# Causal attention, layer normalization and top-one expert feed-forward with residuals

A Trainium2 kernel in Tile, and a series of changes to it. Each change is traced through the code, then its result is given.

The figures in these notes take `B` = 8, `S` = 1024, `D` = 512 and `E` = 8, so `T0` = 48, `EARLY` = 41, `NTILE` = (41, 30) and `NU` = 10. The main loop walks 32 groups of four heads in ten units each: TensorE computes scores, values and projections, ScalarE the exponentials, GpSimd the causal masks, and VectorE the score minima, PSUM evacuations and normalizations. `later` and `pieces` are Python queues of closures that slip normalization and the two `route` passes, which sort tokens into expert tiles, between those units and, for the second `route` and the last normalizations, between the passes of the last loop. The last loop multiplies each 128-token tile gathered from `x1` by its expert's weights out of `big`, normalizes it and scatters it to `out`. Under `tc.manual_schedule()` the order of the code is the order on each engine, semaphores are derived from tile accesses, and three `ps_s` slots, one `bank` tile and one `pv` tile share the eight PSUM banks.

## The inputs

The reference program's inputs, by name, type and shape:

~~~text
L0_attn_x: float32 [8, 1024, 512]
L0_attn_W_Q: float32 [512, 512]
L0_attn_W_K: float32 [512, 512]
L0_attn_W_V: float32 [512, 512]
L0_attn_W_O: float32 [512, 512]
L0_ffn_router_w: float32 [8, 512]
L0_ffn_router_b: float32 [8]
L0_ffn_expert_w: float32 [8, 512, 512]
L0_ffn_expert_b: float32 [8, 512]
~~~

## The kernel

This version passes the check below.

~~~python
import math
from contextlib import ExitStack
import concourse.bass as bass
import concourse.tile as tile
from concourse import mybir
from concourse._compat import with_exitstack
from concourse.masks import make_identity
F32 = mybir.dt.float32
BF16 = mybir.dt.bfloat16
I32 = mybir.dt.int32
AF = mybir.ActivationFunctionType
ALU = mybir.AluOpType
AX = mybir.AxisListType
PSUM = bass.MemoryType.PSUM
DRAM = bass.MemoryType.DRAM
P = 128
HD = 32
LATE = 2
EPS = 1e-5
MASKED = -1e30
@with_exitstack
def attn_moe_kernel(ctx: ExitStack, tc: tile.TileContext, x, xT, wqT, wkT, wvT, woT, rwT, rb, ewT, eb, out):
    nc = tc.nc
    B, S, D = x.shape
    E = rwT.shape[1]
    NH = D // HD
    NK = D // P
    HG = P // HD
    NQT = S // P
    TT = B * NQT
    T0 = TT - LATE * NQT
    EARLY = -(-(T0 * P - E * (P - 1)) // P)
    LEFT = T0 - EARLY
    T1 = LATE * NQT + LEFT
    TOKS = (T0, T1)
    NTILE = (EARLY, (T1 * P + E * (P - 1)) // P)
    SLOTS = (T0, NTILE[1])
    NTOK = B * S
    scale = 1.0 / math.sqrt(HD)
    const = ctx.enter_context(tc.tile_pool(name="const", bufs=1))
    dram = ctx.enter_context(tc.tile_pool(name="dram", bufs=1, space=DRAM))
    ps_s = ctx.enter_context(tc.tile_pool(name="ps_s", bufs=3, space=PSUM))
    ps_1 = ctx.enter_context(tc.tile_pool(name="ps_1", bufs=1, space=PSUM))
    ps_v = ctx.enter_context(tc.tile_pool(name="ps_v", bufs=1, space=PSUM))
    def bank(name):
        return ps_1.tile([P, 512], F32, tag="bank", name=name)
    ident = const.tile([P, P], F32, name="ident")
    make_identity(nc, ident)
    ident_b = const.tile([P, P], BF16, name="ident_b")
    make_identity(nc, ident_b)
    before = const.tile([P, P], F32, name="before")
    nc.gpsimd.memset(before, 1.0)
    nc.gpsimd.affine_select(
        out=before, in_=before, compare_op=ALU.is_gt, fill=0.0, base=0,
        pattern=[[1, P]], channel_multiplier=-1,
    )
    ones = const.tile([P, P], F32, name="ones")
    nc.gpsimd.memset(ones, 1.0)
    eps = const.tile([P, 1], F32, name="eps")
    nc.gpsimd.memset(eps, EPS)
    rev_i = const.tile([P, E], I32, name="rev_i")
    nc.gpsimd.iota(rev_i, pattern=[[-1, E]], base=E, channel_multiplier=0)
    rev = const.tile([P, E], F32, name="rev")
    nc.vector.tensor_copy(rev, rev_i)
    first_i = const.tile([P, max(NTILE)], I32, name="first_i")
    nc.gpsimd.iota(first_i, pattern=[[P, max(NTILE)]], base=0, channel_multiplier=0)
    first = const.tile([P, max(NTILE)], F32, name="first")
    nc.vector.tensor_copy(first, first_i)
    count_i = const.tile([P, P], I32, name="count_i")
    nc.gpsimd.iota(count_i, pattern=[[1, P]], base=0, channel_multiplier=0)
    count_b = const.tile([P, P], BF16, name="count_b")
    nc.vector.tensor_copy(count_b, count_i)
    nc.gpsimd.iota(count_i[:, 0:1], pattern=[[0, 1]], base=0, channel_multiplier=1)
    own_p = const.tile([P, 1], F32, name="own_p")
    nc.vector.tensor_copy(own_p, count_i[:, 0:1])
    rw_sb = const.tile([P, NK, E], F32, name="rw_sb")
    nc.scalar.dma_start(out=rw_sb, in_=rwT.rearrange("(k p) e -> p k e", p=P))
    rb_sb = const.tile([P, E], F32, name="rb_sb")
    nc.scalar.dma_start(out=rb_sb, in_=rb.to_broadcast([P, E]))
    logits = const.tile([P, TT, E], F32, name="logits")
    big = const.tile([P, E, NK, D], F32, name="big")
    x1 = dram.tile([NTOK, D], F32, name="x1")
    route_p = ctx.enter_context(tc.tile_pool(name="route", bufs=1))
    FIELDS = 6
    rec = [None] * 2
    weight = [None] * 2
    gat = [None] * 2
    sca = [None] * 2
    exp_of = [None] * 2
    def tile3(name, shape, dt=F32):
        return route_p.tile(shape, dt, tag=name, name=name)
    def route(s):
        v = {}
        nt, own = TOKS[s], (T0, LATE * NQT)[s]
        sh, sho, sht = [P, nt, E], [P, own, E], [P, NTILE[s], E]
        lg = logits[:, s * T0 : s * T0 + own, :]
        at = lambda name: tile3(name, [P, T0, E])[:, :nt, :]
        values = tile3(f"r_values{s}", [P, nt, FIELDS], BF16)
        GROUP = 4
        def weights():
            v["top"] = top = tile3("r_top", [P, T0])[:, :own]
            nc.vector.tensor_reduce(top, lg, AX.X, ALU.max)
            v["pr"] = pr = at("r_a")[:, :own]
            nc.vector.tensor_tensor(pr, lg, top.unsqueeze(2).to_broadcast(sho), ALU.subtract)
            nc.scalar.activation(pr, pr, AF.Exp)
        def records_of_tokens():
            top, pr = v["top"], v["pr"]
            den = tile3("r_den", [P, T0])[:, :own]
            nc.vector.tensor_reduce(den, pr, AX.X, ALU.add)
            nc.vector.reciprocal(den, den)
            nc.vector.tensor_tensor(pr, pr, den.unsqueeze(2).to_broadcast(sho), ALU.mult)
            nc.vector.tensor_reduce(top, pr, AX.X, ALU.max)
            nc.vector.tensor_scalar_add(values[:, :own, 0], count_b[:, s * T0 : s * T0 + own], 1.0)
            nc.vector.tensor_copy(values[:, :own, 1], own_p.to_broadcast([P, own]))
            part = tile3("r_part", [P, T0])[:, :own]
            nc.vector.tensor_copy(part, top)
            for i in range(3):
                nc.vector.tensor_copy(values[:, :own, 3 + i], part)
                if i < 2:
                    nc.vector.tensor_tensor(part, part, values[:, :own, 3 + i], ALU.subtract)
            if s:
                nc.vector.tensor_copy(
                    values[:, own:, :], rec[0][:, :, EARLY:].rearrange("p f t -> p t f")
                )
        def expert_of_token():
            top, pr = v["top"], v["pr"]
            oh = at("r_b")[:, :own]
            nc.vector.tensor_tensor(oh, pr, top.unsqueeze(2).to_broadcast(sho), ALU.is_equal)
            nc.vector.tensor_tensor(oh, oh, rev.unsqueeze(1).to_broadcast(sho), ALU.mult)
            nc.vector.tensor_reduce(values[:, :own, 2], oh, AX.X, ALU.max)
        def one_hot():
            v["hot"] = hot = at("r_hot")
            nc.vector.tensor_tensor(
                hot, rev.unsqueeze(1).to_broadcast(sh), values[:, :, 2].unsqueeze(2).to_broadcast(sh),
                ALU.is_equal,
            )
        def count(name, which):
            n = nt * E
            ps = bank(f"{name}_ps_{s}")
            nc.tensor.matmul(
                ps[:, :n], lhsT=which, rhs=v["hot"].rearrange("p t e -> p (t e)"), start=True, stop=True
            )
            v[name] = at(f"r_{name}")
            nc.vector.tensor_copy(v[name].rearrange("p t e -> p (t e)"), ps[:, :n])
        def running_sum(step, src, dst):
            src, dst = v[src], at(dst)
            nc.vector.tensor_copy(dst[:, :step, :], src[:, :step, :])
            nc.vector.tensor_tensor(dst[:, step:, :], src[:, step:, :], src[:, : nt - step, :], ALU.add)
            v["src"] = dst
        steps, src = [], "each"
        for i in range(math.ceil(math.log2(nt))):
            steps.append(lambda step=2**i, src=src, dst=("r_a", "r_b")[i % 2]: running_sum(step, src, dst))
            src = "src"
        def less(name, a):
            b = tile3(name, [P, E])
            nc.vector.memset(b[:, 0:1], 0.0)
            nc.vector.tensor_copy(b[:, 1:], a[:, : E - 1])
            return b
        def sum_up(a):
            for e in range(1, E):
                nc.vector.tensor_tensor(a[:, e : e + 1], a[:, e : e + 1], a[:, e - 1 : e], ALU.add)
        def ends():
            cnt_i = tile3("r_cnt_i", [P, E], I32)
            nc.vector.tensor_scalar_add(cnt_i, v["src"][:, nt - 1, :], float(P - 1 if s else 0))
            nc.vector.tensor_scalar(
                cnt_i, cnt_i, 7, 7, ALU.logical_shift_right, ALU.logical_shift_left
            )
            v["end"] = end = tile3(f"r_end{s}", [P, E])
            nc.vector.tensor_copy(end, cnt_i)
            sum_up(end)
            if not s:
                nc.vector.tensor_scalar_min(end, end, float(EARLY * P))
            v["base"] = less("r_base", end)
        def left_over():
            v["full"] = full = tile3("r_full", [P, E])
            nc.vector.tensor_tensor(full, v["end"], v["base"], ALU.subtract)
            past = tile3("r_past", [P, E])
            nc.vector.tensor_tensor(past, v["src"][:, nt - 1, :], full, ALU.subtract)
            sum_up(past)
            v["skip"] = skip = less("r_skip", past)
            nc.vector.tensor_tensor(skip, skip, v["end"], ALU.subtract)
            nc.vector.tensor_scalar_add(skip, skip, float(EARLY * P))
        def place():
            pos = v["src"]
            nc.vector.tensor_tensor(pos, pos, v["each"], ALU.subtract)
            nc.vector.tensor_tensor(pos, pos, v["rank"], ALU.add)
        def place_left_over():
            pos, over = v["src"], v["each"]
            nc.vector.tensor_tensor(over, pos, v["full"].unsqueeze(1).to_broadcast(sh), ALU.is_ge)
            nc.vector.tensor_tensor(over, over, v["skip"].unsqueeze(1).to_broadcast(sh), ALU.mult)
            nc.vector.tensor_tensor(pos, pos, over, ALU.add)
        def slot_of_each():
            pos = v["src"]
            nc.vector.tensor_tensor(pos, pos, v["base"].unsqueeze(1).to_broadcast(sh), ALU.add)
            nc.vector.tensor_tensor(pos, pos, v["hot"], ALU.mult)
            slot = tile3("r_slot", [P, T0])[:, :nt]
            nc.vector.tensor_reduce(slot, pos, AX.X, ALU.add)
            both = tile3("r_both", [P, 2, T0], I32)[:, :, :nt]
            nc.vector.tensor_copy(both[:, 1], slot)
            nc.vector.tensor_scalar(both[:, 0], both[:, 1], 7, None, ALU.logical_shift_right)
            nc.vector.tensor_scalar(both[:, 1], both[:, 1], P - 1, None, ALU.bitwise_and)
            v["at"] = at_b = tile3("r_at", [P, 2, T0], BF16)[:, :, :nt]
            nc.vector.tensor_copy(at_b, both)
        def places(t0):
            n = min(GROUP, nt - t0)
            shp, sht = [P, n, P], [P, n, SLOTS[s]]
            name = ("r_a", "r_b")[t0 // GROUP % 2]
            v["in_tile"] = in_tile = tile3(name, [P, GROUP, P], BF16)[:, :n]
            nc.vector.tensor_tensor(
                in_tile, count_b.unsqueeze(1).to_broadcast(shp),
                v["at"][:, 1, t0 : t0 + n].unsqueeze(2).to_broadcast(shp), ALU.is_equal,
            )
            v["tile"] = tile = tile3("r_hot", [P, GROUP, max(SLOTS)], BF16)[:, :n, : SLOTS[s]]
            nc.vector.tensor_tensor(
                tile, count_b[:, : SLOTS[s]].unsqueeze(1).to_broadcast(sht),
                v["at"][:, 0, t0 : t0 + n].unsqueeze(2).to_broadcast(sht), ALU.is_equal,
            )
        def filled(t0):
            n = min(GROUP, nt - t0)
            sh = [P, FIELDS, SLOTS[s]]
            v["fill"] = fill = []
            for i in range(n):
                if i % 2 == 0:
                    pair = tile3(("r_rank", "r_each")[i // 2], [P, 2, FIELDS, max(SLOTS)], BF16)
                fill.append(pair[:, i % 2, :, : SLOTS[s]])
                nc.vector.tensor_tensor(
                    fill[i], v["tile"][:, i].unsqueeze(1).to_broadcast(sh),
                    values[:, t0 + i].unsqueeze(2).to_broadcast(sh), ALU.mult,
                )
        def to_slots(t0):
            if t0 < 0:
                return
            n, in_tile = min(GROUP, nt - t0), v["in_tile"]
            ps = bank(f"rec_ps_{s}_{t0}")[:, : FIELDS * SLOTS[s]].rearrange("p (f j) -> p f j", f=FIELDS)
            for i in range(n):
                nc.tensor.matmul(
                    ps, lhsT=in_tile[:, i], rhs=v["fill"][i], start=(i == 0), stop=(i == n - 1)
                )
            if t0 == 0:
                rec[s] = tile3(f"r_rec{s}", [P, FIELDS, SLOTS[s]])
                nc.vector.tensor_copy(rec[s], ps)
            else:
                nc.vector.tensor_tensor(rec[s], rec[s], ps, ALU.add)
        def experts_of_tiles():
            past = tile3("r_b", [P, max(NTILE), E])[:, : NTILE[s]]
            nc.vector.tensor_tensor(
                past, first[:, : NTILE[s]].unsqueeze(2).to_broadcast(sht),
                v["end"].unsqueeze(1).to_broadcast(sht), ALU.is_ge,
            )
            ex = tile3("r_ex", [P, max(NTILE)])[:, : NTILE[s]]
            nc.vector.tensor_reduce(ex, past, AX.X, ALU.add)
            exp_of[s] = tile3(f"r_ex_i{s}", [P, NTILE[s]], I32)
            nc.vector.tensor_scalar_min(exp_of[s], ex, float(E - 1))
        def rows():
            n = NTILE[s]
            r = rec[s][:, :, :n]
            weight[s] = tile3(f"r_weight{s}", [P, n])
            nc.vector.tensor_tensor(weight[s], r[:, 3], r[:, 4], ALU.add)
            nc.vector.tensor_tensor(weight[s], weight[s], r[:, 5], ALU.add)
            row, none = tile3("r_row", [P, max(NTILE)])[:, :n], tile3("r_none", [P, max(NTILE)])[:, :n]
            nc.vector.tensor_scalar(row, r[:, 0], -1.0, float(P), ALU.add, ALU.mult)
            nc.vector.tensor_tensor(row, row, r[:, 1], ALU.add)
            nc.vector.tensor_scalar(none, r[:, 0], 0.0, float(NTOK + P), ALU.is_equal, ALU.mult)
            nc.vector.tensor_tensor(row, row, none, ALU.add)
            sca[s] = tile3(f"r_sca{s}", [P, n], I32)
            nc.vector.tensor_copy(sca[s], row)
            gat[s] = tile3(f"r_gat{s}", [P, n], I32)
            nc.vector.tensor_scalar_min(gat[s], row, float(NTOK - 1))
        def wait():
            pass
        def on_bank(f):
            f.bank = True
            return f
        return (
            [weights, wait, records_of_tokens, expert_of_token, one_hot]
            + [on_bank(lambda: count("rank", before)), on_bank(lambda: count("each", ones))]
            + steps + [ends]
            + ([] if s else [left_over])
            + [place]
            + ([] if s else [place_left_over])
            + [slot_of_each, experts_of_tiles]
            + [
                f
                for t0 in range(0, nt, GROUP)
                for f in (on_bank(lambda t=t0: (to_slots(t - GROUP), places(t))), lambda t=t0: filled(t))
            ]
            + [on_bank(lambda: to_slots((nt - 1) // GROUP * GROUP))]
            + [rows]
        )
    AHEAD = 5
    class experts:
        def __init__(self, raw):
            self.raw = raw
            self.got, self.turned, self.y, self.normed = {}, {}, {}, {}
            self.todo = [(s, j) for s in range(2) for j in range(NTILE[s])]
        def prepare(self, st):
            pool = lambda name, bufs: st.enter_context(tc.tile_pool(name=name, bufs=bufs))
            self.fp, bp = pool("ffn", 4), pool("bias", 1)
            eb_sb = bp.tile([E, D], F32, name="eb_sb")
            nc.sync.dma_start(out=eb_sb, in_=eb.rearrange("a (e o) -> (a e) o", e=E))
            eb_parts = bp.tile([E, 3, D], BF16, name="eb_parts")
            self.bias = bp.tile([3, E, D], BF16, name="bias")
            self.ones = bp.tile([3, P], BF16, name="bias_ones")
            nc.vector.memset(self.ones, 1.0)
            self.eb = eb_sb, eb_parts
        def split_bias(self):
            eb_sb, eb_parts = self.eb
            for i in range(3):
                nc.vector.tensor_copy(eb_parts[:, i], eb_sb)
                if i < 2:
                    nc.vector.tensor_tensor(eb_sb, eb_sb, eb_parts[:, i], ALU.subtract)
                nc.sync.dma_start(out=self.bias[i : i + 1], in_=eb_parts[:, i])
        def step(self, i):
            todo = self.todo
            self.fetch(i + AHEAD)
            if i + 1 < len(todo):
                self.turn(*todo[i + 1])
            if i < len(todo):
                self.times(*todo[i])
            if i:
                self.store(*todo[i - 1])
            if i < len(todo):
                self.norm(*todo[i])
        def fetch(self, i):
            if i >= len(self.todo):
                return
            s, j = self.todo[i]
            if i % 2 == 0:
                self.pair = self.raw.tile([P, 2, D], F32, tag="raw", name=f"g_{s}_{j}")
            g = self.pair[:, i % 2]
            nc.gpsimd.indirect_dma_start(
                out=g,
                out_offset=None,
                in_=x1[: NTOK if s else T0 * P, :],
                in_offset=bass.IndirectOffsetOnAxis(ap=gat[s][:, j : j + 1], axis=0),
                bounds_check=(NTOK if s else T0 * P) - 1,
                oob_is_err=True,
            )
            e = nc.values_load(
                exp_of[s][0:1, j : j + 1],
                engines=[mybir.EngineType.PE],
                min_val=0,
                max_val=E - 1,
                skip_runtime_bounds_check_because="a count of at most E, cut to E - 1",
            )
            self.got[s, j] = g, e
        def turn(self, s, j):
            g, _ = self.got[s, j]
            t_ps = bank(f"gT_ps_{s}_{j}")
            for k in range(NK):
                nc.tensor.transpose(t_ps[:, k * P : (k + 1) * P], g[:, k * P : (k + 1) * P], ident)
            gT = self.fp.tile([P, NK, P], F32, tag="gT", name=f"gT_{s}_{j}")
            nc.scalar.copy(gT.rearrange("p k t -> p (k t)"), t_ps)
            self.turned[s, j] = gT
        def times(self, s, j):
            _, e = self.got[s, j]
            gT = self.turned.pop((s, j))
            self.y[s, j] = y_ps = ps_s.tile([P, 2, 512], F32, tag="s", name=f"y_{s}_{j}")[:, 0]
            nc.tensor.matmul(
                y_ps, lhsT=self.ones, rhs=self.bias[:, bass.ds(e, 1), :].rearrange("p a o -> p (a o)"),
                start=True, stop=False,
            )
            for k in range(NK):
                nc.tensor.matmul(
                    y_ps, lhsT=gT[:, k, :],
                    rhs=big[:, bass.ds(e, 1), k, :].rearrange("p a o -> p (a o)"),
                    start=False, stop=(k == NK - 1),
                )
        def norm(self, s, j):
            (h, _), y_ps = self.got.pop((s, j)), self.y.pop((s, j))
            nc.vector.scalar_tensor_tensor(h, y_ps, weight[s][:, j : j + 1], h, ALU.mult, ALU.add)
            stats = self.fp.tile([P, 6], F32, tag="stats", name=f"ystats_{s}_{j}")
            nc.vector.bn_stats(stats, h)
            mv = self.fp.tile([P, 2], F32, tag="mv", name=f"ymv_{s}_{j}")
            nc.vector.bn_aggr(mv, stats)
            rstd = self.fp.tile([P, 1], F32, tag="rstd", name=f"yrstd_{s}_{j}")
            nc.scalar.activation(rstd, mv[:, 1:2], AF.Sqrt, bias=eps)
            self.normed[s, j] = h, mv, rstd
        def store(self, s, j):
            h, mv, rstd = self.normed.pop((s, j))
            nc.vector.reciprocal(rstd, rstd)
            nc.vector.tensor_scalar(h, h, mv[:, 0:1], rstd, ALU.subtract, ALU.mult)
            nc.gpsimd.indirect_dma_start(
                out=out,
                out_offset=bass.IndirectOffsetOnAxis(ap=sca[s][:, j : j + 1], axis=0),
                in_=h,
                in_offset=None,
                bounds_check=NTOK - 1,
                oob_is_err=False,
            )
    def attention():
        with ExitStack() as st:
            pool = lambda name, bufs: st.enter_context(tc.tile_pool(name=name, bufs=bufs))
            wp, hp, cp, work, small = pool("w", 1), pool("h", 5), pool("ctx", 6), pool("work", 1), pool("small", 4)
            NRAW = 7
            raw = pool("raw", NRAW)
            st2 = ExitStack()
            pool2 = lambda name, bufs: st2.enter_context(tc.tile_pool(name=name, bufs=bufs))
            vp, prob = pool2("v", 1), pool2("prob", 4)
            NG = NH // HG
            NC = S // 512
            NP = B * NG
            HALF = NQT // 2
            w_sb = {name: big[:, i] for i, name in enumerate(("wq", "wk", "wv"))}
            w_sb["wo"] = wp.tile([P, NK, D], F32, name="wo")
            ewT_todo = list(range(E))
            def load_expert(i):
                ewT_todo.remove(i)
                nc.sync.dma_start(out=big[:, i], in_=ewT[i].rearrange("(k p) o -> p k o", p=P))
            ones_b = const.tile([P, P], BF16, name="ones_b")
            nc.gpsimd.memset(ones_b, 1.0)
            wide_mask = const.tile([P, 640], BF16, name="wide_mask")
            nc.gpsimd.memset(wide_mask, 0.0)
            nc.gpsimd.affine_select(
                out=wide_mask[:, 512:], in_=wide_mask[:, 512:], compare_op=ALU.is_ge, fill=-MASKED,
                base=0, pattern=[[-1, P]], channel_multiplier=1,
            )
            parts = const.tile([P, NQT, HG, HD], BF16, name="parts")
            nc.gpsimd.memset(parts, 0.0)
            rwx = const.tile([P, NK, HD], F32, name="rwx")
            nc.gpsimd.memset(rwx, 0.0)
            rwc = const.tile([P, NK, HD], F32, name="rwc")
            nc.gpsimd.memset(rwc, 0.0)
            power = const.tile([P, HALF], F32, name="power")
            nc.gpsimd.memset(power, -0.5)
            fold = const.tile([P, E], F32, name="fold")
            nc.vector.tensor_tensor(fold, ident[:, 0:E], ident[:, HD : HD + E], ALU.add)
            for k in range(2, NK):
                nc.vector.tensor_tensor(fold, fold, ident[:, k * HD : k * HD + E], ALU.add)
            xT_sb, Q, K, V, H, MV, ctxT, mT = {}, {}, {}, {}, {}, {}, {}, {}
            def load_w(name, w, k0=0, k1=NK):
                nc.sync.dma_start(
                    out=w_sb[name][:, k0:k1], in_=w.rearrange("(k p) o -> p k o", p=P)[:, k0:k1]
                )
            def load_x(b, c, k0=0, k1=NK):
                xT_sb[b, c] = big[:, 3 + c]
                nc.sync.dma_start(
                    out=xT_sb[b, c][:, k0:k1],
                    in_=xT[b].rearrange("(k p) s -> p k s", p=P)[:, k0:k1, c * 512 : c * 512 + 512],
                )
            def halves(name, mm, after, get=bank):
                cell = {}
                def first():
                    cell["ps"] = get(name)
                    for k in range(NK // 2):
                        mm(cell["ps"], k)
                def second():
                    for k in range(NK // 2, NK):
                        mm(cell["ps"], k)
                    after(cell["ps"])
                return first, second
            def project_qk(n, c, name, get=bank):
                b, g = divmod(n, NG)
                dst = Q if name == "wq" else K
                if c == 0:
                    at = 2 * (name == "wk")
                    dst[n] = big[:, 5 + n % 3, at : at + 2, :].rearrange("p k t -> p (k t)")
                cols = slice(c * 512, c * 512 + 512)
                def mm(ps, k):
                    nc.tensor.matmul(
                        ps, lhsT=w_sb[name][:, k, g * P : (g + 1) * P], rhs=xT_sb[b, c][:, k, :],
                        start=(k == 0), stop=(k == NK - 1),
                    )
                def after(ps):
                    if name == "wq":
                        nc.vector.tensor_scalar_mul(dst[n][:, cols], ps, -scale)
                    else:
                        nc.vector.tensor_copy(dst[n][:, cols], ps)
                return halves(f"ps_{name}_{n}_{c}", mm, after, get)
            v_free = list(range(NQT + HALF))
            v_slot = {}
            def project_v(b, i):
                c, o = divmod(i * P, 512)
                def after(ps):
                    v_slot[b, i] = v_free.pop(0)
                    V[b, i] = vp.tile([P, D], F32, tag=f"V{v_slot[b, i]}", name=f"V_{b}_{i}")
                    nc.vector.tensor_copy(V[b, i], ps)
                return halves(
                    f"psv_{b}_{i}",
                    lambda ps, k: nc.tensor.matmul(
                        ps, lhsT=xT_sb[b, c][:, k, o : o + P], rhs=w_sb["wv"][:, k, :],
                        start=(k == 0), stop=(k == NK - 1),
                    ),
                    after,
                )
            def part(qt, c0, c1, at=0, to=0):
                return qt, c0, c1, at, to + c0
            m_units = [[part(2, 0, 384), part(0, 0, 128, 384, 384)], [part(4, 0, 512)]]
            m_units += [[part(4, 512, 640), part(1, 0, 256, 128, 640)]]
            m_units += [[part(5, 0, 384)], [part(5, 384, 768)], [part(6, 0, 448)], [part(6, 448, 896)]]
            m_units += [[part(3, 0, 512)], [part(7, 0, 512)], [part(7, 512, 1024)]]
            assert S == 1024 and sum(c1 - c0 for us in m_units for _, c0, c1, _, _ in us) == P * 36
            NU = len(m_units)
            low, lowA, sums, raws = {}, {}, {}, {}
            rows_todo, rows_at, logged, split = [], {}, {}, {}
            def maxima(n, u):
                if u == 0:
                    low[n] = small.tile([P, NQT, HG], F32, tag="low", name=f"low_{n}")
                    lowA[n] = small.tile([P, NQT, HG], F32, tag="lowA", name=f"lowA_{n}")
                    sums[n] = small.tile([P, NQT, HG], F32, tag="sums", name=f"sums_{n}")
                tiles = [ps_s.tile([P, 2, 512], F32, tag="s", name=f"m_{n}_{u}_{pr}") for pr in range(2)]
                for qt, c0, c1, at, _ in m_units[u]:
                    for h in range(HG):
                        r = slice(h * HD, h * HD + HD)
                        nc.tensor.matmul(
                            tiles[h // 2][:, h % 2, at : at + c1 - c0], lhsT=Q[n][r, qt * P : (qt + 1) * P],
                            rhs=K[n][r, c0:c1], start=True, stop=True,
                        )
                for h in range(HG):
                    if m_units[u][0][1] == 0:
                        raws[n, h] = raw.tile([P, S], F32, tag="raw", name=f"raw_{n}_{u}_{h}")
                    for qt, c0, c1, at, to in m_units[u]:
                        w, last = c1 - c0, c1 == (qt + 1) * P
                        least = low[n] if last else lowA[n]
                        nc.vector.tensor_tensor_reduce(
                            out=raws[n, h][:, to : to + w], in0=tiles[h // 2][:, h % 2, at : at + w],
                            in1=wide_mask[:, 640 - w :] if last else wide_mask[:, :w],
                            scale=1.0, scalar=lowA[n][:, qt, h : h + 1] if c0 else -MASKED,
                            op0=ALU.add, op1=ALU.min, accum_out=least[:, qt, h : h + 1],
                        )
                        if last:
                            rows_todo.append((n, qt, h, raws[n, h], to - c0))
            credit = [0.0]
            def exp_sums(t):
                room = NRAW - (HG if m_units[(t + 1) % NU][0][1] == 0 else 0)
                credit[0] = min(credit[0], 0) + P * 36 * HG / NU
                while rows_todo:
                    held = len({id(r[3]) for r in rows_todo})
                    if credit[0] <= 0 and held <= room:
                        break
                    n, qt, h, a, to = rows_todo.pop(0)
                    w = (qt + 1) * P
                    credit[0] -= w
                    nc.scalar.activation(
                        a[:, to : to + w], a[:, to : to + w], AF.Exp, scale=-1.0, bias=low[n][:, qt, h : h + 1],
                        accum_out=sums[n][:, qt, h : h + 1],
                    )
                    if (qt, h) == (NQT - 1, HG - 1):
                        nc.scalar.activation(sums[n], sums[n], AF.Ln)
                        logged[n] = t
            def split_maxima(n):
                t = sums[n]
                nc.vector.tensor_tensor(t, t, low[n], ALU.subtract)
                nc.vector.tensor_copy(parts[:, :, :, 0], t)
                for i in range(1, 3):
                    nc.vector.tensor_tensor(t, t, parts[:, :, :, i - 1], ALU.subtract)
                    nc.vector.tensor_copy(parts[:, :, :, i], t)
            def turn_maxima(n):
                assert split[n]
                t_ps = ps_1.tile([P, S], BF16, tag="bank", name=f"mT_ps_{n}")
                for qt in range(NQT):
                    nc.tensor.transpose(
                        t_ps[:, qt * P : (qt + 1) * P], parts[:, qt].rearrange("p h d -> p (h d)"), ident_b
                    )
                mT[n] = small.tile([P, S], BF16, tag="mT", bufs=2, name=f"mT_{n}")
                nc.vector.tensor_copy(mT[n], t_ps)
            s_units = [(0, (0,)), (0, (1,)), (0, (2, 3))]
            s_units += [(1, js) for js in ((0,), (6, 7), (1,), (5,), (2,), (3,), (4,))]
            assert len(s_units) == NU
            p_sb, acc = {}, {}
            def blocks(u):
                c, js = s_units[u]
                at = 0
                for j in js:
                    q0 = max(c * 512, j * P)
                    yield j, q0, c * 512 + 512 - q0, at
                    at += c * 512 + 512 - q0
            def exps(n, u):
                c, js = s_units[u]
                tiles = [ps_s.tile([P, 2, 512], F32, tag="s", name=f"s_{n}_{u}_{pr}") for pr in range(2)]
                for j, q0, w, at in blocks(u):
                    for h in range(HG):
                        r = slice(h * HD, h * HD + 3)
                        nc.tensor.matmul(
                            tiles[h // 2][:, h % 2, at : at + w], lhsT=ones_b[r, :], rhs=mT[n][r, q0 : q0 + w],
                            start=True, stop=False,
                        )
                    for h in range(HG):
                        r = slice(h * HD, h * HD + HD)
                        nc.tensor.matmul(
                            tiles[h // 2][:, h % 2, at : at + w], lhsT=K[n][r, j * P : (j + 1) * P],
                            rhs=Q[n][r, q0 : q0 + w], start=False, stop=True,
                        )
                wide = at + w
                for pr in range(2):
                    p = prob.tile([P, 2, 512], F32, tag="p", name=f"p_{n}_{u}_{pr}")
                    nc.scalar.activation(p[:, :, :wide], tiles[pr][:, :, :wide], AF.Exp, scale=-1.0)
                    for j, q0, w, at in blocks(u):
                        if j * P >= c * 512:
                            nc.gpsimd.affine_select(
                                out=p[:, :, at : at + P], in_=p[:, :, at : at + P], compare_op=ALU.is_ge,
                                fill=0.0, base=0, pattern=[[0, 2], [1, P]], channel_multiplier=-1,
                            )
                    p_sb[n, u, pr] = p
            def values(n, u):
                b, g = divmod(n, NG)
                c, js = s_units[u]
                first, last = u in (0, 3), u in (2, NU - 1)
                if first:
                    acc[n] = ps_v.tile([P, 512], F32, tag="pv", name=f"pv_{n}_{c}")
                ps = [p_sb.pop((n, u, pr)) for pr in range(2)]
                for j, q0, w, at in blocks(u):
                    for h in range(HG):
                        ch = (g * HG + h) * HD
                        nc.tensor.matmul(
                            acc[n][h * HD : h * HD + HD, 512 - w :], lhsT=V[b, j][:, ch : ch + HD],
                            rhs=ps[h // 2][:, h % 2, at : at + w], start=first, stop=last and j == js[-1],
                        )
                    if g == NG - 1 and c == NC - 1:
                        v_free.append(v_slot.pop((b, j)))
                if last:
                    if c == 0:
                        ctxT[n] = cp.tile([P, S], F32, tag="ctx", name=f"ctx_{n}")
                    nc.vector.tensor_copy(ctxT[n][:, c * 512 : c * 512 + 512], acc.pop(n))
            def fetch_h(b, qt):
                if (b, qt) not in H and qt < NQT:
                    H[b, qt] = hp.tile([P, D], F32, tag="h", name=f"h_{b}_{qt}")
                    nc.sync.dma_start(out=H[b, qt], in_=x[b, qt * P : (qt + 1) * P, :])
            rstd = {}
            later = []
            def output(b, qt, get=bank):
                def after(o_ps):
                    h = H[b, qt]
                    nc.vector.tensor_tensor(h, o_ps, h, ALU.add)
                    if qt == 0:
                        MV[b] = small.tile([P, NQT, 2], F32, tag="mv", name=f"mv_{b}")
                        rstd[b] = small.tile([P, NQT], F32, tag="rstd", name=f"rstd_{b}")
                    stats = small.tile([P, 6], F32, tag="stats", name=f"stats_{b}_{qt}")
                    nc.vector.bn_stats(stats, h)
                    nc.vector.bn_aggr(MV[b][:, qt, :], stats)
                    q0 = qt - HALF + 1
                    if q0 % HALF == 0:
                        r = rstd[b][:, q0 : qt + 1]
                        nc.vector.tensor_scalar_add(r, MV[b][:, q0 : qt + 1, 1], EPS)
                        nc.gpsimd.tensor_tensor(r, r, power[:, :HALF], ALU.pow)
                        later.extend(lambda q=q: normalize(b, q) for q in range(q0, qt + 1))
                        if qt == NQT - 1:
                            later.insert(1, lambda: finish_logits(b))
                first, second = halves(
                    f"o_{b}_{qt}",
                    lambda ps, k: nc.tensor.matmul(
                        ps, lhsT=ctxT[b * NG + k][:, qt * P : (qt + 1) * P], rhs=w_sb["wo"][:, k, :],
                        start=(k == 0), stop=(k == NK - 1),
                    ),
                    after, get,
                )
                def fetch_and_first():
                    fetch_h(b, qt)
                    fetch_h(b, qt + 1)
                    first()
                return fetch_and_first, second
            def normalize(b, qt):
                h, t = H.pop((b, qt)), b * NQT + qt
                nc.vector.tensor_scalar(
                    h, h, MV[b][:, qt, 0:1], rstd[b][:, qt : qt + 1], ALU.subtract, ALU.mult
                )
                nc.sync.dma_start(out=x1[t * P : (t + 1) * P, :], in_=h)
            def center_router():
                ps = bank("rw_mean")
                for k in range(NK):
                    nc.tensor.matmul(ps[:, :E], lhsT=ones, rhs=rw_sb[:, k, :], start=(k == 0), stop=(k == NK - 1))
                mean = small.tile([P, E], F32, tag="rw_mean", bufs=1, name="rw_mean_sb")
                nc.vector.tensor_scalar_mul(mean, ps[:, :E], 1.0 / D)
                for k in range(NK):
                    nc.vector.tensor_tensor(rwx[:, k, :E], rw_sb[:, k, :], mean, ALU.subtract)
            def router_of_ctx(k):
                cell = {}
                def turn():
                    t_ps = bank(f"woT_ps_{k}")
                    for o in range(NK):
                        nc.tensor.transpose(
                            t_ps[:, o * P : (o + 1) * P], w_sb["wo"][:, k, o * P : (o + 1) * P], ident
                        )
                    cell["t"] = hp.tile([P, D], F32, tag="h", name=f"woT_{k}")
                    nc.vector.tensor_copy(cell["t"], t_ps)
                def times():
                    ps = bank(f"rwc_ps_{k}")
                    for o in range(NK):
                        nc.tensor.matmul(
                            ps[:, :E], lhsT=cell["t"][:, o * P : (o + 1) * P], rhs=rwx[:, o, :E],
                            start=(o == 0), stop=(o == NK - 1),
                        )
                    nc.vector.tensor_copy(rwc[:, k, :E], ps[:, :E])
                return [turn, times]
            L = {}
            def logits_x(b, c, get=bank):
                ps = get(f"lx_{b}_{c}")
                for k in range(NK):
                    nc.tensor.matmul(
                        ps[k * HD : (k + 1) * HD, :], lhsT=rwx[:, k, :], rhs=xT_sb[b, c][:, k, :],
                        start=True, stop=True,
                    )
                L[b, c] = work.tile([P, 512], F32, tag=f"l{c}", name=f"l_{b}_{c}")
                nc.vector.tensor_copy(L[b, c], ps)
            def logits_ctx(b, c, get=bank):
                ps = get(f"lc_{b}_{c}")
                for k in range(NK):
                    nc.tensor.matmul(
                        ps[k * HD : (k + 1) * HD, :], lhsT=rwc[:, k, :],
                        rhs=ctxT[b * NG + k][:, c * 512 : c * 512 + 512], start=True, stop=True,
                    )
                nc.vector.tensor_tensor(L[b, c], ps, L[b, c], ALU.add)
            def turn_logits(b, get=bank):
                ps = get(f"lt_{b}")
                for qt in range(NQT):
                    c, o = divmod(qt * P, 512)
                    nc.tensor.matmul(
                        ps[:, qt * E : (qt + 1) * E], lhsT=L[b, c][:, o : o + P], rhs=fold, start=True, stop=True
                    )
                nc.vector.tensor_copy(
                    logits[:, b * NQT : (b + 1) * NQT, :].rearrange("p t e -> p (t e)"), ps[:, : NQT * E]
                )
            def finish_logits(b):
                a, sh = logits[:, b * NQT : (b + 1) * NQT, :], [P, NQT, E]
                nc.vector.tensor_tensor(a, a, rstd[b].unsqueeze(2).to_broadcast(sh), ALU.mult)
                nc.vector.tensor_tensor(a, a, rb_sb.unsqueeze(1).to_broadcast(sh), ALU.add)
                if b in (B - LATE - 1, B - 1):
                    pieces.extend(route(b // (B - 1)))
            LEAD = NU + 3
            FREE = (1, 2, 4, 5)
            pieces = []
            free_at = {(NP - 4, 0): [2], (NP - 3, 8): [0, 1, 3, 4]}
            for i in range(3):
                free_at[NP - 3 + i, NU - 1] = [5 + (NP - 3 + i) % 3]
            def maxima_at(t):
                if t < NP * NU:
                    maxima(*divmod(t, NU))
            def after_maxima(t):
                for n in [n for n in logged if logged[n] < t]:
                    del logged[n]
                    split_maxima(n)
                    split[n] = True
            def run_all(fs):
                for f in fs:
                    f()
            is_open = [False]
            def half():
                if fill:
                    f = fill.pop(0)
                    run_all(f)
                    is_open[0] ^= bool(f)
            def pair_bank(name):
                return ps_s.tile([P, 2, 512], F32, tag="s", name=name)[:, 0]
            for k in range(NK):
                load_x(0, 0, k, k + 1)
                load_w("wq", wqT, k, k + 1)
            load_w("wk", wkT)
            load_x(0, 1)
            load_w("wv", wvT)
            load_w("wo", woT)
            for c in range(NC):
                for name in ("wq", "wk"):
                    run_all(project_qk(0, c, name, pair_bank))
            fill = [project_qk(1, c, name) for c in range(NC) for name in ("wq", "wk")]
            fill += [project_v(0, i) for i in range(NQT)]
            for t in range(LEAD):
                maxima_at(t)
                if fill:
                    run_all(fill.pop(0))
                exp_sums(t)
                after_maxima(t)
                if t == LEAD - 1:
                    center_router()
            turn_maxima(0)
            moe = experts(raw)
            for n in range(NP):
                b, g = divmod(n, NG)
                fill = []
                if n + 2 < NP:
                    fill += [project_qk(n + 2, c, name) for c in range(NC) for name in ("wq", "wk")]
                if g < 2:
                    if b:
                        fill += [output(b - 1, qt) for qt in range(g * HALF, (g + 1) * HALF)]
                    else:
                        fill += [router_of_ctx(k) for k in range(g * 2, g * 2 + 2)]
                elif b + 1 < B:
                    fill += [project_v(b + 1, i) for i in range((g - 2) * HALF, (g - 1) * HALF)]
                if n == NP - 1:
                    fill = [((), ())] * HALF + [output(b, qt) for qt in range(HALF)]
                fill = [[f] if f else [] for fs in fill for f in fs]
                free = FREE if len(fill) == 2 * NU - len(FREE) else range(1, 2 * NU + 1 - len(fill))
                if len(fill) <= NU or n == NP - 1:
                    free = ()
                end = {}
                if g == 0 and b:
                    end[2] = lambda: logits_ctx(b - 1, 0)
                    end[6] = lambda: logits_ctx(b - 1, 1)
                    end[8] = lambda: turn_logits(b - 1)
                if g == 1:
                    end[2] = lambda: logits_x(b, 0)
                    end[6] = lambda: logits_x(b, 1)
                if n + 1 < NP:
                    end[NU - 1] = lambda: turn_maxima(n + 1)
                for u in range(NU):
                    t = n * NU + u + LEAD
                    maxima_at(t)
                    half()
                    exps(n, u)
                    exp_sums(t)
                    if u not in free:
                        half()
                    if n or u:
                        values(*divmod(n * NU + u - 1, NU))
                    after_maxima(t)
                    if u in end:
                        end[u]()
                    if g == 1 and b + 1 < B and u in (2, 6):
                        load_x(b + 1, (2, 6).index(u))
                    if later:
                        later.pop(0)()
                    if pieces and not (is_open[0] and hasattr(pieces[0], "bank")):
                        pieces.pop(0)()
                    if n == NP - 1 and u > NU - 1 - AHEAD:
                        assert not pieces and not rows_todo
                        moe.fetch(u - NU + AHEAD)
                    if (n, u) in free_at:
                        for i in free_at[n, u]:
                            load_expert(i)
                assert not fill or n == NP - 1
            values(NP - 1, NU - 1)
            st2.close()
            moe.prepare(st)
            for c in range(NC):
                logits_ctx(B - 1, c, pair_bank)
            moe.turn(*moe.todo[0])
            moe.split_bias()
            run_all(output(B - 1, HALF, pair_bank))
            assert not ewT_todo
            for i in range(len(moe.todo) + 1):
                qt = HALF + 1 + i
                if qt < NQT:
                    run_all(output(B - 1, qt, pair_bank))
                if i == 0:
                    turn_logits(B - 1, pair_bank)
                assert i + AHEAD != EARLY or not pieces
                moe.step(i)
                for _ in range(2 if i % 3 else 1):
                    if later or pieces:
                        (later or pieces).pop(0)()
    with tc.manual_schedule():
        attention()
def kernel(L0_attn_x, L0_attn_W_Q, L0_attn_W_K, L0_attn_W_V, L0_attn_W_O,
           L0_ffn_router_w, L0_ffn_router_b, L0_ffn_expert_w, L0_ffn_expert_b):
    import numpy as np
    import concourse.bacc as bacc
    from concourse.bass_utils import run_bass_kernel_spmd
    x = np.asarray(L0_attn_x)
    ew = np.asarray(L0_ffn_expert_w)
    arrays = {
        "x": x,
        "xT": x.transpose(0, 2, 1),
        "wqT": np.asarray(L0_attn_W_Q).T,
        "wkT": np.asarray(L0_attn_W_K).T,
        "wvT": np.asarray(L0_attn_W_V).T,
        "woT": np.asarray(L0_attn_W_O).T,
        "rwT": np.asarray(L0_ffn_router_w).T,
        "rb": np.asarray(L0_ffn_router_b).reshape(1, -1),
        "ewT": ew.transpose(0, 2, 1),
        "eb": np.asarray(L0_ffn_expert_b).reshape(1, -1),
    }
    nc = bacc.Bacc("TRN2", target_bir_lowering=False, num_devices=1)
    ins, args = {}, []
    for name, a in arrays.items():
        a = np.ascontiguousarray(a)
        ins[f"in_{name}"] = a
        args.append(nc.dram_tensor(f"in_{name}", a.shape, mybir.dt.from_np(a.dtype), kind="ExternalInput").ap())
    b, s, d = x.shape
    args.append(nc.dram_tensor("out_0", (b * s, d), F32, kind="ExternalOutput").ap())
    with tile.TileContext(nc) as tc:
        attn_moe_kernel(tc, *args)
    r = run_bass_kernel_spmd(nc, [ins], core_ids=[0])
    return r.results[0]["out_0"].reshape(b, s, d)
~~~

## The check

Each version is built for the chip and then run in the instruction-level simulator with its race detector on. The run must end, and the outputs must be finite and agree with the reference within bounds. A version can fail by a data race (a PSUM bank conflict among them), a semaphore race, a deadlock, NaN or inf, wrong values, a read of memory that it has not written, or a refusal by the build. The simulator fills memory that was never written with NaN and refuses most reads of bytes that still belong to an earlier tile. Tile gives a tile its slot at its first write; tiles of one tag take their slots in the order in which the code first writes them, while other ready work may be reordered; a deadlock over slots is found when the kernel is built.

## Change 1, to the kernel above

~~~diff
--- before.py
+++ after.py
@@ -302,9 +302,6 @@
             self.bias = bp.tile([3, E, D], BF16, name="bias")
             self.ones = bp.tile([3, P], BF16, name="bias_ones")
             nc.vector.memset(self.ones, 1.0)
-            self.eb = eb_sb, eb_parts
-        def split_bias(self):
-            eb_sb, eb_parts = self.eb
             for i in range(3):
                 nc.vector.tensor_copy(eb_parts[:, i], eb_sb)
                 if i < 2:
@@ -823,7 +820,6 @@
             for c in range(NC):
                 logits_ctx(B - 1, c, pair_bank)
             moe.turn(*moe.todo[0])
-            moe.split_bias()
             run_all(output(B - 1, HALF, pair_bank))
             assert not ewT_todo
             for i in range(len(moe.todo) + 1):
~~~

The change removes `split_bias` and runs its copies, subtractions and DMAs inside `prepare`, ahead of the last `logits_ctx` calls and the first `moe.turn`. Two things are to be checked: whether the `eb_sb` load that the Vector copies await can finish without any Vector work queued behind those copies, and whether `self.bias` holds all three parts of `eb_sb` before `times` reads it.

`nc.sync.dma_start(out=eb_sb, ...)` stands on the sync queue behind DMAs written earlier: `load_expert` calls, `fetch_h` loads and the `x1` stores of `normalize`. Those wait for TensorE reads of `big` and for Vector calls that all precede `prepare`. `st2.close()` follows `values(NP - 1, NU - 1)`, so where the `bias` pool overlies `v` or `prob`, the last readers of those tiles also come earlier, as does the Vector copy into `ctxT` that ends that call. The load needs nothing queued behind the copies, and Vector reaches `logits_ctx` once they finish.

The loop makes three casts to BF16 with a subtraction after the first and the second, all on Vector and in the same sequence. Each DMA into `self.bias[i : i + 1]` waits for its own `eb_parts[:, i]`, and together the three fill partitions 0, 1 and 2.

The first reader is the matmul with `rhs=self.bias[:, bass.ds(e, 1), :]` in `times`, reached from `moe.step(0)`. All three DMAs precede it in the code, so it waits for their completions and reads only written bytes.

Verdict: it passes the check.

Result: the version passed the check.

## Change 2, on top of change 1

~~~diff
--- before.py
+++ after.py
@@ -96,7 +96,7 @@
         lg = logits[:, s * T0 : s * T0 + own, :]
         at = lambda name: tile3(name, [P, T0, E])[:, :nt, :]
         values = tile3(f"r_values{s}", [P, nt, FIELDS], BF16)
-        GROUP = 4
+        GROUP = 5
         def weights():
             v["top"] = top = tile3("r_top", [P, T0])[:, :own]
             nc.vector.tensor_reduce(top, lg, AX.X, ALU.max)
@@ -204,37 +204,31 @@
         def places(t0):
             n = min(GROUP, nt - t0)
             shp, sht = [P, n, P], [P, n, SLOTS[s]]
-            name = ("r_a", "r_b")[t0 // GROUP % 2]
-            v["in_tile"] = in_tile = tile3(name, [P, GROUP, P], BF16)[:, :n]
+            v["in_tile"] = in_tile = tile3("r_in_tile", [P, GROUP, P], BF16)[:, :n]
             nc.vector.tensor_tensor(
                 in_tile, count_b.unsqueeze(1).to_broadcast(shp),
                 v["at"][:, 1, t0 : t0 + n].unsqueeze(2).to_broadcast(shp), ALU.is_equal,
             )
-            v["tile"] = tile = tile3("r_hot", [P, GROUP, max(SLOTS)], BF16)[:, :n, : SLOTS[s]]
+            v["tile"] = tile = tile3("r_tile", [P, GROUP, max(SLOTS)], BF16)[:, :n, : SLOTS[s]]
             nc.vector.tensor_tensor(
                 tile, count_b[:, : SLOTS[s]].unsqueeze(1).to_broadcast(sht),
                 v["at"][:, 0, t0 : t0 + n].unsqueeze(2).to_broadcast(sht), ALU.is_equal,
             )
         def filled(t0):
             n = min(GROUP, nt - t0)
-            sh = [P, FIELDS, SLOTS[s]]
-            v["fill"] = fill = []
+            v["fill"] = fill = tile3("r_fill", [P, GROUP, FIELDS, max(SLOTS)], BF16)[:, :n, :, : SLOTS[s]]
             for i in range(n):
-                if i % 2 == 0:
-                    pair = tile3(("r_rank", "r_each")[i // 2], [P, 2, FIELDS, max(SLOTS)], BF16)
-                fill.append(pair[:, i % 2, :, : SLOTS[s]])
+                sh = [P, FIELDS, SLOTS[s]]
                 nc.vector.tensor_tensor(
-                    fill[i], v["tile"][:, i].unsqueeze(1).to_broadcast(sh),
+                    fill[:, i], v["tile"][:, i].unsqueeze(1).to_broadcast(sh),
                     values[:, t0 + i].unsqueeze(2).to_broadcast(sh), ALU.mult,
                 )
         def to_slots(t0):
-            if t0 < 0:
-                return
-            n, in_tile = min(GROUP, nt - t0), v["in_tile"]
+            n = min(GROUP, nt - t0)
             ps = bank(f"rec_ps_{s}_{t0}")[:, : FIELDS * SLOTS[s]].rearrange("p (f j) -> p f j", f=FIELDS)
             for i in range(n):
                 nc.tensor.matmul(
-                    ps, lhsT=in_tile[:, i], rhs=v["fill"][i], start=(i == 0), stop=(i == n - 1)
+                    ps, lhsT=v["in_tile"][:, i], rhs=v["fill"][:, i], start=(i == 0), stop=(i == n - 1)
                 )
             if t0 == 0:
                 rec[s] = tile3(f"r_rec{s}", [P, FIELDS, SLOTS[s]])
@@ -242,7 +236,7 @@
             else:
                 nc.vector.tensor_tensor(rec[s], rec[s], ps, ALU.add)
         def experts_of_tiles():
-            past = tile3("r_b", [P, max(NTILE), E])[:, : NTILE[s]]
+            past = tile3("r_tiles", [P, max(NTILE), E])[:, : NTILE[s]]
             nc.vector.tensor_tensor(
                 past, first[:, : NTILE[s]].unsqueeze(2).to_broadcast(sht),
                 v["end"].unsqueeze(1).to_broadcast(sht), ALU.is_ge,
@@ -282,9 +276,8 @@
             + [
                 f
                 for t0 in range(0, nt, GROUP)
-                for f in (on_bank(lambda t=t0: (to_slots(t - GROUP), places(t))), lambda t=t0: filled(t))
+                for f in (lambda t=t0: places(t), lambda t=t0: filled(t), on_bank(lambda t=t0: to_slots(t)))
             ]
-            + [on_bank(lambda: to_slots((nt - 1) // GROUP * GROUP))]
             + [rows]
         )
     AHEAD = 5
@@ -826,7 +819,7 @@
                 qt = HALF + 1 + i
                 if qt < NQT:
                     run_all(output(B - 1, qt, pair_bank))
-                if i == 0:
+                if qt == NQT:
                     turn_logits(B - 1, pair_bank)
                 assert i + AHEAD != EARLY or not pieces
                 moe.step(i)
~~~

The change sets `GROUP` to 5, gives the slot-building tiles their own tags, runs `to_slots` as a piece after `filled`, and moves the last `turn_logits` to `qt == NQT`. Two things are to be checked: whether the `pieces` of each `route` are used up before `fetch` needs `gat` and `exp_of`, and whether `turn_logits` writes `logits` before `finish_logits` reads them.

`route(0)` now yields 50 pieces. They start at `n` = 26, `u` = 0, one per unit, and a half-open bank holds back `to_slots` twice; `rows` runs at `n` = 31, `u` = 1, before the first `fetch` at `u` = 5. `route(1)` yields 32, gone by `i` = 23, ahead of the fetch of its tiles at `i` = 36. The `turn_logits` move is a fault: `finish_logits(7)` is popped at `i` = 2 and `turn_logits` follows at `i` = 3. That needs a run to show, and the build stops earlier, over space.

Per partition, the new tags take: `r_in_tile` 5·128·2 = 1280 bytes, `r_tile` 5·48·2 = 480, `r_fill` 5·6·48·2 = 2880, `r_tiles` 41·8·4 = 1312, together 5952. `r_a`, `r_b`, `r_hot`, `r_rank` and `r_each` stay at 48·8·4 = 1536, because `at` still asks for that.

The Trainium skill's "SBUF — State Buffer" gives 208 KiB usable. The pools opened before `prob` left at most 17,120 bytes; now at most 11,168 remain. `prob` needs four 4096-byte tiles, 16,384 bytes, and cannot be placed.

Verdict: the build refuses it.

Result: the version was refused by the build.

~~~text
ValueError: Not enough space for pool "prob" with 16 kb per partition, max_allocated=0 in MemoryType.SB. There was 10.75 kb per partition left
  Pool allocated at kernel.py:388
  line 859, in kernel: attn_moe_kernel(tc, *args)
~~~

## Change 3, on top of change 1

~~~diff
--- before.py
+++ after.py
@@ -42,6 +42,8 @@
     ps_s = ctx.enter_context(tc.tile_pool(name="ps_s", bufs=3, space=PSUM))
     ps_1 = ctx.enter_context(tc.tile_pool(name="ps_1", bufs=1, space=PSUM))
     ps_v = ctx.enter_context(tc.tile_pool(name="ps_v", bufs=1, space=PSUM))
+    def pair_bank(name):
+        return ps_s.tile([P, 2, 512], F32, tag="s", name=name)[:, 0]
     def bank(name):
         return ps_1.tile([P, 512], F32, tag="bank", name=name)
     ident = const.tile([P, P], F32, name="ident")
@@ -136,7 +138,7 @@
             )
         def count(name, which):
             n = nt * E
-            ps = bank(f"{name}_ps_{s}")
+            ps = (bank, pair_bank)[s](f"{name}_ps_{s}")
             nc.tensor.matmul(
                 ps[:, :n], lhsT=which, rhs=v["hot"].rearrange("p t e -> p (t e)"), start=True, stop=True
             )
~~~

The change defines `pair_bank` beside `bank` and has `count` take its PSUM tile from `ps_s` when `s` is 1. Two things are to be checked: whether each `s` slot that `count` takes is released by work queued ahead of its matmul, and whether the `nt * E` columns written by `count` fit the half of the tile that `pair_bank` returns.

`finish_logits(B - 1)` is popped in pass 2 of the last loop, and the three `normalize` calls behind it use up passes 3 and 4. The second `route` gives two pieces in pass 5, one in pass 6 and two in pass 7, so both `count` pieces run in pass 8, after `moe.step(8)`. The `s` tiles around them are first written in this order: `y` of passes 6, 7 and 8, rank, each, `y` of pass 9.

With `bufs=3`, rank takes the slot of pass 6 and each that of pass 7. The reader of those is `scalar_tensor_tensor` in `norm`, already on Vector in its own pass. The `y` tiles of passes 10 and 11 take over the two count slots, which the `tensor_copy` in `count` has emptied. Every release precedes its waiter, and `hot` was made in pass 7.

`nt` is `T1` = 16 + 7 = 23, so `n` is 184 columns, 736 bytes. `pair_bank` returns 512 fp32 columns, one 2 KiB bank, and a single matmul with `start=True, stop=True` fills the part that the copy reads.

Verdict: it passes the check.

Result: the version passed the check.

## Change 4, to the kernel above

~~~diff
--- before.py
+++ after.py
@@ -42,6 +42,8 @@
     ps_s = ctx.enter_context(tc.tile_pool(name="ps_s", bufs=3, space=PSUM))
     ps_1 = ctx.enter_context(tc.tile_pool(name="ps_1", bufs=1, space=PSUM))
     ps_v = ctx.enter_context(tc.tile_pool(name="ps_v", bufs=1, space=PSUM))
+    def pair_bank(name):
+        return ps_s.tile([P, 2, 512], F32, tag="s", name=name)[:, 0]
     def bank(name):
         return ps_1.tile([P, 512], F32, tag="bank", name=name)
     ident = const.tile([P, P], F32, name="ident")
@@ -136,7 +138,7 @@
             )
         def count(name, which):
             n = nt * E
-            ps = bank(f"{name}_ps_{s}")
+            ps = (bank, pair_bank)[s](f"{name}_ps_{s}")
             nc.tensor.matmul(
                 ps[:, :n], lhsT=which, rhs=v["hot"].rearrange("p t e -> p (t e)"), start=True, stop=True
             )
~~~

The change adds an outer `pair_bank` and lets `count` in the second `route` use a `ps_s` tile in place of the single `bank` tile. Two things are to be checked: whether `ps[:, :n]` stays inside one PSUM bank for the second `route`, and whether the `s` slots pass between `count`, `times` and `turn_logits` without a wait on work queued later.

`ps_s` tiles are `[P, 2, 512]` F32, 4 KiB or two banks, and `pair_bank` returns index 0, the first 2 KiB. In the second `route`, `nt` is 23 and `E` is 8, so `ps[:, :n]` covers 184 columns, 736 bytes from the start of that bank. The Trainium skill's "PSUM — Partial Sum Buffer" limits one matmul to one bank, and this one stays inside. The outer `pair_bank` uses the same pool and tag as the one in `attention`, so PSUM still holds 3·2 + 1 + 1 = 8 banks.

`turn_logits` runs at `i` = 0: the tiles before `lt_7` are `lc_7_1`, `o_7_4` and `o_7_5`, so it takes the slot of `lc_7_1`, which the add into `L` has read. The `y` of pass 1 reuses the slot of `lt_7` after its copy into `logits`.

Both `count` pieces fall in pass 8, after `moe.step(8)`. They reuse the `y` slots of passes 6 and 7, read by `norm` there; `times` of passes 10 and 11 reuses theirs after the `tensor_copy` in `count`. Each wait is on Vector work written earlier, so no circle forms.

Verdict: it passes the check.

Result: the version passed the check.
